# A change to a kernel

A Trainium2 kernel in raw Bass. Each change is traced through the code before it is run; then its result is given, and at the end why.

## The inputs

The reference program's inputs, by name, type and shape:

~~~text
x: float32 [32, 64, 256]
ctx_2048: float32 [32, 64, 256]
L0_attn_w_q: float32 [256, 2048]
L0_attn_b_q: float32 [2048]
L0_attn_w_k: float32 [256, 2048]
L0_attn_b_k: float32 [2048]
L0_attn_w_v: float32 [256, 2048]
L0_attn_b_v: float32 [2048]
L0_attn_w_o: float32 [2048, 256]
L0_attn_b_o: float32 [256]
L0_xattn_w: float32 [256]
L0_xattn_u: float32 [256]
L0_ffn_gate_w: float32 [16, 256]
L0_ffn_expert_up_w: float32 [16, 352, 256]
L0_ffn_expert_down_w: float32 [16, 256, 176]
L0_ffn_shared_up_w: float32 [704, 256]
L0_ffn_shared_down_w: float32 [256, 352]
L1_attn_Wq: float32 [256, 256]
L1_attn_Wk: float32 [256, 256]
L1_attn_Wv: float32 [256, 256]
L1_attn_Wout: float32 [256, 256]
L1_attn_lambda_q1: float32 [8]
L1_attn_lambda_k1: float32 [8]
L1_attn_lambda_q2: float32 [8]
L1_attn_lambda_k2: float32 [8]
L1_attn_rms_weight: float32 [16]
L1_xattn_decay: float32 []
L1_xattn_W_in: float32 [256, 256]
L1_xattn_b_in: float32 [256]
L1_xattn_W_out: float32 [256, 256]
L1_xattn_b_out: float32 [256]
L1_xattn_gamma: float32 [256]
L1_xattn_beta: float32 [256]
L1_ffn_weight: float32 [256, 256]
L1_ffn_rram_variation: float32 [256, 256]
~~~

## The kernel

This version passes the check below. Parts that the changes do not touch are left out, as marked.

~~~python
import numpy as np
import concourse.bass as bass
from concourse import mybir
from contextlib import ExitStack
BATCH, SEQ, DIM = 32, 64, 256
P = 128
KC = DIM // P
TOK = 256
NBLK = BATCH * SEQ // TOK
TC = TOK // P
BB = TOK // SEQ
NEG = -1e38
H0, D0 = 16, 128
GH = 4
# ... lines 15 to 49 left out
def attention_and_wkv(nc, x, ctx_ch, w_qkv, w_o, b_qkv, b_o, wkv_wu, ident_h, mask_h, x_mid):
# ... lines 51 to 55 left out
    with ExitStack() as st:
# ... lines 57 to 85 left out
        qk = sb("qk", [P, 2, GH, 2, TOK])
# ... lines 87 to 268 left out
        def _(pe):
# ... lines 270 to 300 left out
            def scores(n, par):
# ... lines 302 to 306 left out
                for c in range(TC):
                    for hh in range(GH):
                        for s in range(2):
                            t0 = c * P + s * SEQ
                            mm = nc.tensor.matmul(
                                p_score[SEQ * s:SEQ * s + SEQ, c * GH + hh, :],
                                qk[:, par, hh, 0, t0:t0 + SEQ], qk[:, par, hh, 1, t0:t0 + SEQ],
# ... lines 314 to 422 left out
        def _(act):
# ... lines 424 to 433 left out
            def copy_qk(n, g, hh, par):
# ... lines 435 to 438 left out
                for o in range(2):
                    ins = nc.scalar.activation(qk[:, par, hh, o, :],
# ... lines 441 to 732 left out
def experts_and_layer1(nc, x_mid, summary, w_up, w_down, gate, sel_h, w_qk, w_v, w_wo, lambdas,
# ... lines 734 to 739 left out
    with ExitStack() as st:
# ... lines 741 to 760 left out
        circ = sb("circ", [P, P])
# ... lines 762 to 768 left out
        xin = sb("xin", [P, TC, DIM])
        xres = sb("xres", [P, TC, DIM])
        xnm = sb("xnm", [P, TC, DIM])
        xtn = sb("xtn", [P, KC, TOK])
        xt_hi = sb("xt_hi", [P, KC, TOK], f32r)
        xt_lo = sb("xt_lo", [P, KC, TOK], f32r)
        silu = sb("silu", [P, 2, TOK])
        act_w = sb("act_w", [P, 2, 2, TOK])
        lg_t = sb("lg_t", [NEXP, TOK])
        lg = sb("lg", [P, TC, NEXP])
        r2 = sb("r2", [P, 5, TC])
        gpad = sb("gpad", [P, TC, 16])
        grep = sb("grep", [P, TC, 16])
        gtop = sb("gtop", [P, TC, 8])
        gsel = sb("gsel", [P, TC, 8])
        gmask = sb("gmask", [P, TC, 4])
        epad = sb("epad", [P, TC, 24])
        erep = sb("erep", [P, TC, 24])
        etop = sb("etop", [P, TC, 8])
        esel = sb("esel", [P, TC, 8])
        cw = sb("cw", [P, TC, NEXP])
        cw16 = sb("cw16", [P, TC, 3, 32], bf16)
        cw_t = sb("cw_t", [96, TOK], bf16)
        nstat = sb("nstat", [P, 5, TC, 6])
        nmv = sb("nmv", [P, 5, TC, 2])
        nrs = sb("nrs", [P, 5, TC])
        x3 = sb("x3", [P, TC, DIM])
        att = sb("att", [P, TC, DIM])
        xt1 = sb("xt1", [P, KC, TOK])
        bc = sb("bc", [P, TC, DIM])
        rope = sb("rope", [P, 2, TOK])
        q_bd = sb("q_bd", [P, 4, TC, P])
        UW = USUB * SEQ
        work = sb("work", [P, 5 * UW])
        k_bd = work[:, 0:2 * UW].rearrange("p (n a b) -> p n a b", n=2, b=SEQ)
        ex = work[:, 2 * UW:4 * UW].rearrange("p (n a b) -> p n a b", n=2, b=SEQ)
        k_st = work[:, 4 * UW:].rearrange("p (m c b) -> p m c b", m=4, b=SEQ)
        TW = 2 * KC * P
        stage = [work[:, n * 2 * TW:(n + 1) * 2 * TW] for n in range(2)]
        rmx = sb("rmx", [P, 2, USUB])
        rsm = sb("rsm", [P, USUB])
        rin = sb("rin", [P, 2, USUB])
        dif = sb("dif", [P, 2, USUB // 2 * SEQ])
        wt = sb("wt", [P, 2, 2, P])
        v_bd = sb("v_bd", [P, TC, 2, H1 // 2, 32])
        ss = sb("ss", [P, 2 * H1])
        ssr = sb("ssr", [P, 2 * H1])
        keep = sb("keep", [P, 2 * H1])
        xq = sb("xq", [P, TC, DIM], bf16)
        xq_t = sb("xq_t", [P, KC, TOK], bf16)
        xq_a = ex[:, 0, :, :].rearrange("p a b -> p (a b)")
        xq_b = ex[:, 1, :, :].rearrange("p a b -> p (a b)")
        sq = rope[:, :, :].rearrange("p a b -> p (a b)")
        att_t = rope
        x4 = wt[:, :, :, :].rearrange("p a b c -> p a (b c)")
        zn = dif
        p_g = pb("p_g", [P, 2, TOK])
        p_u = pb("p_u", [P, 2, TOK])
        p_c = pb("p_c", [P, 2, TOK])
        p_acc = pb("p_acc", [P, TC, DIM])
        p_s = [pb(f"p_s{n}", [P, 2 * TOK]) for n in range(2)]
        p_m = pb("p_m", [P, 2 * TOK])
        p_o = pb("p_o", [P, TC, DIM])
        names = """d_early f_done f_read f_chain g_read d_const d_w0 d_w1 d_x d_res d_bc d_out s_set set_chain const16 w_hi_done w_lo_done
            pre_done pre_read g_done u_done c_done tanh_done t_done a_done down_done x3_ready
            m_chain l_chain lnv0 lnv1 lnv2 lnv3 lnv4 lnr0 lnr1 lnr2 lnr3 lnr4 xn_ready xt_hi_done
            xt_split exg_done cw_ready n1_ready l_done l_read s_done s_read qk_ready
            kbd_ready inv1_ready scaled dif_ready pv_done o_read abs_done ss_ready
            ssr_ready att_ready xq_ready exp1_done""".split()
        S = {n: sem(n) for n in names}
        LAST = NBLK - 1
        NCONST = 13
        X_T, LG, LG_T, CW_T = range(4)
        NPRE = 4
        T1, VAL, CD, AT_T = 0, 1, 2, 2 + NUNIT
        NL = 3 + NUNIT
        XQ_T, FFN = range(2)
        NF = 2
        WOUT = 4 + NUNIT
        NS = 5 + NUNIT
# ... lines 849 to 858 stand in the diff
            7: [("pre_gate",), ("sum", 6), ("sum", 7), ("pv", 2), ("pv", 3), ("circ", 4), ("circ", 5)],
# ... lines 860 to 867 stand in the diff
            for a in SCHED[p]:
                if a[0] in ("qk", "score", "wout"):
                    SPOS[a] = len(SPOS)
        assert SPOS[("wout",)] == WOUT
        def sequence(i, parts, moe, stage_of, pre_of, end):
            for p in range(NPAIR):
                if "experts" in parts:
                    moe(i, p)
                for what, *args in SCHED[p]:
                    if what.startswith("pre_"):
                        if "prepare" in parts and what in pre_of:
                            pre_of[what](i + 1, *args)
                    elif what.startswith("f_"):
                        if "finish" in parts and what in stage_of:
                            stage_of[what](i - 2, *args)
                    elif "attend" in parts and what in stage_of:
                        stage_of[what](i - 1, *args)
            if "experts" in parts:
                end(i)
        FIRST, SECOND = {"experts", "prepare"}, {"experts", "prepare", "attend"}
        FULL = {"experts", "prepare", "attend", "finish"}
        FINAL = {"experts", "attend", "finish"}
        DRAIN = [{"attend", "finish"}, {"finish"}]
        PRE = [a for p in range(NPAIR) for a in SCHED[p] if a[0].startswith("pre_")]
        UT = [(u // 4, u // 2 % 2, u % 2) for u in range(NUNIT)]
        block = st.enter_context(nc.Block())
        @block.sync
        def _(sp):
            def weights(p):
                w = slice(2 * p, min(2 * p + 2, FT))
                n = (w.stop - w.start) * TW
                wait(sp, S["w_lo_done"], p - 1)
                sp.dma_start(stage[p % 2][:, 0:n], w_up[:, 2 * p * TW:2 * p * TW + n]
                             ).then_inc(S[f"d_w{p % 2}"], 16)
                sp.dma_start(down[:, w, :], w_down[:, w, :]).then_inc(S[f"d_w{p % 2}"], 16)
            sp.dma_start(xin[:, :, :], mid_blk[0]).then_inc(S["d_x"], 16)
            sp.dma_start(ident[:, :], ident_h).then_inc(S["d_early"], 16)
            sp.dma_start(gate_w[:, :, :], gate).then_inc(S["d_early"], 16)
            weights(0)
            sp.dma_start(sel[:, :, :], sel_h).then_inc(S["d_early"], 16)
            weights(1)
            sp.wait_ge(S["xn_ready"], 1)
            sp.dma_start(xin[:, :, :], mid_blk[1]).then_inc(S["d_x"], 16)
            sp.dma_start(xres[:, :, :], mid_blk[0]).then_inc(S["d_res"], 16)
            for p in range(2, NPAIR):
                weights(p)
            for dst, src in ((rope_t, rope_h), (bd_mask, bd_mask_h), (circ, circ_h), (mask16, mask_h),
                             (qk_w, w_qk), (v_w, w_v), (wo_w, w_wo), (rms_c, rms_col)):
                sp.dma_start(dst.ap(), src).then_inc(S["d_const"], 16)
            sp.dma_start(gamma_r[:, :], gamma.partition_broadcast(P)).then_inc(S["d_const"], 16)
            sp.dma_start(beta_r[:, :], beta.partition_broadcast(P)).then_inc(S["d_const"], 16)
            sp.dma_start(lam[:, :, :].rearrange("p a b -> p (a b)"),
                         lambdas.partition_broadcast(P)).then_inc(S["d_const"], 16)
            sp.dma_start(att[:, :, :], w_ffn[:, 0]).then_inc(S["d_const"], 16)
            sp.dma_start(xt1[:, :, :], w_ffn[:, 1]).then_inc(S["d_const"], 16)
            def residual(i):
                sp.wait_ge(S["x3_ready"], i)
                sp.dma_start(xres[:, :, :], mid_blk[i]).then_inc(S["d_res"], 16)
            def store(b):
                sp.wait_ge(S["f_read"], NF * (b + 1))
                sp.dma_start(out_blk[b], bc[:, :, :]).then_inc(S["d_out"], 16)
            def load(i):
                sp.wait_ge(S["xn_ready"], i)
                sp.dma_start(xin[:, :, :], mid_blk[i]).then_inc(S["d_x"], 16)
            def summary_load(b):
                wait(sp, S["d_out"], 16 * b)
                for s in range(2):
                    sp.dma_start(bc[SEQ * s:SEQ * s + SEQ, :, :],
                                 sum_blk[b][s].partition_broadcast(SEQ)).then_inc(S["d_bc"], 16)
            residual(1)
            load(2)
# ... lines 939 to 946 stand in the diff
                store(i - 2)
                if i <= NBLK:
                    summary_load(i - 1)
            sp.wait_ge(S["d_out"], 16 * NBLK)
        @block.gpsimd
        def _(pool):
            pool.memset(half[:, :], -0.5).then_inc(S["s_set"], 1)
            pool.memset(q_bd[:, :, :, :], 0.0).then_inc(S["s_set"], 1)
            pool.memset(v_bd[:, :, :, :, :], 0.0).then_inc(S["s_set"], 1)
            pool.memset(cw16[:, :, :, :], 0.0).then_inc(S["s_set"], 1)
            pool.memset(gpad[:, :, :], -1.0).then_inc(S["s_set"], 1)
            pool.memset(gsel[:, :, :], -1.0).then_inc(S["s_set"], 1)
            pool.memset(epad[:, :, :], -1.0).then_inc(S["s_set"], 1)
            pool.memset(esel[:, :, :], -1.0).then_inc(S["s_set"], 1)
            pool.wait_ge(S["s_set"], 8)
            pool.memset(cw16[:, :, 0, NEXP:NEXP + 1], 1.0).then_inc(S["s_set"], 1)
            def power(n, b):
                pool.wait_ge(S[f"lnv{n}"], b + 1)
                pool.tensor_tensor(nrs[:, n, :], nmv[:, n, :, 1], half[:, 0:TC], ALU.pow
                                   ).then_inc(S[f"lnr{n}"], 1)
            def spread_keys(b, u):
                m, hf, c = UT[u]
                if u % 4 == 0:
                    pool.wait_ge(S["qk_ready"], 4 * b + (2 if m == 0 else 4))
                    if u == 0:
                        wait(pool, S["d_const"], 16 * NCONST)
                if u >= 2:
                    pool.wait_ge(S["s_done"], NS * b + SPOS[("score", u - 2)] + 1)
                else:
                    wait(pool, S["s_done"], NS * b)
                pool.tensor_tensor(
                    k_bd[:, u % 2, :, :],
                    k_st[:, 2 * m + hf, c, :].unsqueeze(1).broadcast_to([P, USUB, SEQ]),
                    bd_mask[:, :].unsqueeze(2).broadcast_to([P, USUB, SEQ]), ALU.mult
                ).then_inc(S["kbd_ready"], 1)
            def scale(b, u):
                pool.wait_ge(S["inv1_ready"], NUNIT * b + u + 1)
                if u >= 2:
                    pool.wait_ge(S["l_done"], NL * b + CD + u - 1)
                else:
                    wait(pool, S["l_done"], NL * b)
                    wait(pool, S["xq_ready"], b)
                pool.tensor_tensor(ex[:, u % 2, :, :], ex[:, u % 2, :, :],
                                   rin[:, u % 2, :].unsqueeze(2).broadcast_to([P, USUB, SEQ]),
                                   ALU.mult).then_inc(S["scaled"], 1)
                pool.wait_ge(S["scaled"], NUNIT * b + u + 1)
                pool.tensor_tensor(dif[:, u % 2, :].rearrange("p (a b) -> p a b", b=SEQ),
                                   ex[:, u % 2, 0:USUB:2, :], ex[:, u % 2, 1:USUB:2, :], ALU.add
                                   ).then_inc(S["dif_ready"], 1)
            def rms(b):
                pool.wait_ge(S["ss_ready"], b + 1)
                pool.tensor_tensor(ssr[:, :], ss[:, :], half[:, :], ALU.pow).then_inc(S["ssr_ready"], 1)
            def sum_stage(b, u):
                scale(b, u)
            def moe(i, p):
                pass
            stages = {"norm1": lambda b: power(1, b), "keys": spread_keys, "sum": sum_stage,
                      "rms": rms, "f_norm_z": lambda b: power(2, b), "f_norm_y": lambda b: power(3, b),
                      "f_norm_x": lambda b: power(4, b)}
            pres = {"pre_norm": lambda b: power(0, b)}
            def end(i):
                pass
            power(0, 0)
            sequence(0, FIRST, moe, stages, pres, end)
            sequence(1, SECOND, moe, stages, pres, end)
            with pool.Fori(2, LAST) as i:
                sequence(i, FULL, moe, stages, pres, end)
            sequence(LAST, FINAL, moe, stages, pres, end)
            for n in range(2):
                sequence(NBLK + n, DRAIN[n], moe, stages, pres, end)
        @block.tensor
        def _(pe):
            tenant = {"last": None}
            def split3(out, l_hi, l_lo, r_hi, r_lo, start, stop):
                nc.tensor.matmul(out, l_hi, r_hi, start=start, stop=False, skip_group_check=True)
                nc.tensor.matmul(out, l_hi, r_lo, start=False, stop=False, skip_group_check=True)
                return nc.tensor.matmul(out, l_lo, r_hi, start=False, stop=stop, skip_group_check=True)
            def bank_free():
                if tenant["last"] is not None:
                    pe.wait_ge(*tenant["last"])
# ... lines 1027 to 1060 left out
            def pre_cw(b):
# ... lines 1062 to 1115 left out
            def qk(b, n):
                m, which = n // 2, n % 2
                pe.wait_ge(S["l_read"], NL * b + T1 + 1)
                bank = s_bank(b, SPOS[("qk", n)])
# ... lines 1120 to 1125 left out
            def val(b):
# ... lines 1127 to 1132 left out
            def score(b, u):
                m, hf, c = UT[u]
                pe.wait_ge(S["kbd_ready"], NUNIT * b + u + 1)
                bank = s_bank(b, SPOS[("score", u)])
# ... lines 1137 to 1141 left out
            def circ_stage(b, u):
                pe.wait_ge(S["dif_ready"], NUNIT * b + u + 1)
                bank_free()
                for q in range(2):
                    mm = nc.tensor.matmul(p_m[:, q * P:q * P + P], dif[:, u % 2, q * P:q * P + P],
                                          circ[:, :], start=True, stop=True)
# ... lines 1148 to 1164 left out
            def wout(b):
# ... lines 1166 to 1192 left out
            stages = {"t1": t1, "qk": qk, "val": val, "score": score, "circ": circ_stage, "pv": pv,
                      "at": attn_t, "wout": wout, "f_xqt": xq_transpose, "f_ffn": ffn}
            pres = {"pre_xt": pre_xt, "pre_gate": pre_gate, "pre_soft": pre_soft, "pre_cw": pre_cw}
            pe.wait_ge(S["d_early"], 16 * 3)
            for what, in PRE:
                if what == "pre_cw":
# ... lines 1199 to 1212 left out
        def _(act):
# ... lines 1214 to 1225 left out
            def pre_cw(b):
# ... lines 1227 to 1245 left out
            def val(b):
# ... lines 1247 to 1255 left out
            def exp1(b, u):
                act.wait_ge(S["s_read"], NS * b + SPOS[("score", u)] + 1)
# ... lines 1258 to 1275 left out
            stages = {"t1": t1, "val": val, "score": exp1, "circ": circ_copy, "rms": rms, "at": at_copy}
            pres = {"pre_xt": pre_xt, "pre_gate": pre_gate, "pre_soft": pre_soft, "pre_cw": pre_cw}
# ... lines 1278 to 1306 left out
        def _(dve):
# ... lines 1308 to 1324 left out
            chains = {}
            def pre_norm(b):
# ... lines 1327 to 1329 left out
                chains["m"] = Chain(dve, S["m_chain"], b, M_STEPS)
                norm(chains["m"], 0, b, xin, xnm, "xn_ready")
            def pre_soft(b):
                ch = chains["m"]
# ... lines 1334 to 1339 left out
            def pre_top(b):
                ch = chains["m"]
# ... lines 1342 to 1384 left out
            def pre_cw(b):
# ... lines 1386 to 1396 left out
                dve.wait_ge(S["u_done"], n + 1)
                dve.wait_ge(S["g_read"], n + 1)
                wait(dve, S["down_done"], NPAIR * i + max(p - 1, 0))
                a = act_w[:, p % 2, 0:w, :]
                nc.vector.tensor_tensor(a, p_u[:, 0:w, :], silu[:, 0:w, :], ALU.mult
                                        ).then_inc(S["t_done"], 1)
                dve.wait_ge(S["c_done"], n + 1)
                dve.wait_ge(S["t_done"], n + 1)
                nc.vector.tensor_tensor(a, p_c[:, 0:w, :], a, ALU.mult).then_inc(S["a_done"], 1)
            def end(i):
                dve.wait_ge(S["down_done"], NPAIR * (i + 1))
                dve.wait_ge(S["d_res"], 16 * (i + 1))
                wait(dve, S["s_read"], NS * i)
                nc.vector.tensor_tensor(x3[:, :, :], p_acc[:, :, :], xres[:, :, :], ALU.add
                                        ).then_inc(S["x3_ready"], 1)
            def norm1(b):
                dve.wait_ge(S["x3_ready"], b + 1)
                wait(dve, S["n1_ready"], b)
                wait(dve, S["l_done"], NL * b)
                chains["l"] = Chain(dve, S["l_chain"], b, L_STEPS)
                norm(chains["l"], 1, b, x3, att, "n1_ready")
            def qk(b, n):
                ch = chains["l"]
                m, which = n // 2, n % 2
                dve.wait_ge(S["s_done"], NS * b + SPOS[("qk", n)] + 1)
                if n == 0:
                    wait(dve, S["s_done"], NS * b)
                else:
                    dve.wait_ge(S["qk_ready"], 4 * b + n)
                dst = rope[:, :, :].rearrange("p o (b t) -> p o b t", t=SEQ)
                bank = p_s[SPOS[("qk", n)] % 2][:, :].rearrange("p (o b t) -> p o b t", o=2, t=SEQ)
                for o in range(2):
                    ins = nc.vector.tensor_tensor(
                        dst[:, o], bank[:, o],
                        rope_t[:, o, :].unsqueeze(1).broadcast_to([P, BB, SEQ]), ALU.mult)
                    if o == 0:
                        ch.also(ins)
                ins.then_inc(S["s_read"], 1)
                dve.wait_ge(S["s_read"], NS * b + SPOS[("qk", n)] + 1)
                if which:
                    wait(dve, S["kbd_ready"], NUNIT * b)
                for hf in range(2):
                    for s in range(2):
                        rows, to = slice(SEQ * hf, SEQ * hf + SEQ), slice(SEQ * s, SEQ * s + SEQ)
                        src = rope[:, :, :].rearrange("p o (c s t) -> p o c s t", c=TC, s=2)
                        o_ap = (k_st[to, 2 * m + hf, :, :] if which
                                else q_bd[to, 2 * m + hf, :, SEQ * s:SEQ * s + SEQ])
                        ins = nc.vector.tensor_tensor(o_ap, src[rows, 0, :, s, :],
                                                      src[rows, 1, :, s, :], ALU.add)
                        if not (hf and s):
                            ch.also(ins)
                ins.then_inc(S["qk_ready"], 1)
            def score(b, u):
                ch = chains["l"]
                dve.wait_ge(S["s_done"], NS * b + SPOS[("score", u)] + 1)
                if u < 2:
                    wait(dve, S["xq_ready"], b)
                wait(dve, S["dif_ready"], NUNIT * b + max(u - 1, 0))
                bank = p_s[SPOS[("score", u)] % 2][:, :].rearrange("p (a b) -> p a b", b=SEQ)
                ch(nc.vector.tensor_reduce(rmx[:, u % 2, :], bank, AX.X, ALU.max))
                nc.vector.tensor_tensor(ex[:, u % 2, :, :], bank,
                                        rmx[:, u % 2, :].unsqueeze(2).broadcast_to([P, USUB, SEQ]),
                                        ALU.subtract).then_inc(S["s_read"], 1)
            def sums(b, u):
                ch = chains["l"]
                dve.wait_ge(S["exp1_done"], NUNIT * b + u + 1)
                wait(dve, S["scaled"], NUNIT * b + max(u - 1, 0))
                ch(nc.vector.tensor_reduce(rsm[:, :], ex[:, u % 2, :, :], AX.X, ALU.add))
                ch(nc.vector.reciprocal(rin[:, u % 2, :], rsm[:, :]))
                nc.vector.tensor_scalar(rin[:, u % 2, 1:USUB:2], rin[:, u % 2, 1:USUB:2],
                                        neg_lam[:, 0:1], None, ALU.mult).then_inc(S["inv1_ready"], 1)
            def rms(b):
                ch = chains["l"]
                dve.wait_ge(S["abs_done"], b + 1)
                ch(nc.vector.tensor_scalar(sq, sq, SUM_LIMIT ** 0.5, None, ALU.min))
                ch(nc.vector.tensor_tensor(sq, sq, sq, ALU.mult))
                ch(nc.vector.tensor_reduce(ss[:, :], sq.rearrange("p (h e) -> p h e", e=16),
                                           AX.X, ALU.add))
                ch.also(nc.vector.tensor_scalar(keep[:, :], ss[:, :], SUM_LIMIT, None, ALU.is_lt))
                ch(nc.vector.tensor_scalar(ss[:, :], ss[:, :], SUM_LIMIT, RMS_SCALE ** -2 / 16,
# ... lines 1477 to 1482 stand in the diff
                a3 = att[:, :, :].rearrange("p c (h e) -> p (c h) e", e=16)
                nc.vector.tensor_tensor(a3, a3, ssr[:, :].unsqueeze(2).broadcast_to([P, 2 * H1, 16]),
                                        ALU.mult).then_inc(S["att_ready"], 1)
            def wout(b):
                dve.wait_ge(S["s_done"], NS * b + WOUT + 1)
                nc.vector.tensor_tensor(x4, x3[:, :, :],
                                        p_s[WOUT % 2][:, :].rearrange("p (c d) -> p c d", c=TC),
                                        ALU.add).then_inc(S["s_read"], 1)
                chains["l"].end()
            def norm_z(b):
                chains["f"] = ch = Chain(dve, S["f_chain"], b, F_STEPS)
                dve.wait_ge(S["s_read"], NS * b + WOUT + 1)
                norm(ch, 2, b, x4, zn, None)
                dve.wait_ge(S["d_bc"], 32 * (b + 1))
                ch(nc.vector.tensor_tensor(zn[:, :, :], zn[:, :, :], bc[:, :, :], ALU.add))
            def norm_y(b):
                ch = chains["f"]
                norm(ch, 3, b, zn, zn, None)
                ch(nc.vector.tensor_tensor(zn[:, :, :], zn[:, :, :],
                                           gamma_r[:, :].unsqueeze(1).broadcast_to([P, TC, DIM]), ALU.mult))
                ch(nc.vector.tensor_tensor(zn[:, :, :], zn[:, :, :],
                                           beta_r[:, :].unsqueeze(1).broadcast_to([P, TC, DIM]), ALU.add))
                ch(nc.vector.tensor_tensor(x4, x4, zn[:, :, :], ALU.add))
            def norm_x(b):
                ch = chains["f"]
                norm(ch, 4, b, x4, zn, None)
                flat = zn[:, :, :].rearrange("p a b -> p (a b)")
                ch.also(nc.vector.tensor_scalar(xq_a, flat, TH_X, SC_X, ALU.is_gt, ALU.mult))
                ch(nc.vector.tensor_scalar(xq_b, flat, -TH_X, SC_X, ALU.is_lt, ALU.mult))
                nc.vector.tensor_tensor(xq[:, :, :].rearrange("p a b -> p (a b)"), xq_a, xq_b,
                                        ALU.subtract).then_inc(S["xq_ready"], 1)
                ch.end()
            def xq_copy(b):
                dve.wait_ge(S["f_done"], NF * b + XQ_T + 1)
                nc.vector.tensor_copy(xq_t[:, :, :].rearrange("p a b -> p (a b)"),
                                      p_m[:, :].bitcast(bf16)[:, 0:KC * TOK]
                                      ).then_inc(S["f_read"], 1)
            def ffn(b):
                dve.wait_ge(S["f_done"], NF * b + FFN + 1)
# ... lines 1522 to 1528 stand in the diff
                dve.wait_ge(S["d_const"], 16 * NCONST)
                ch = Chain(dve, S["set_chain"], 0, 0)
                ch(nc.vector.tensor_tensor(lam[:, 0:2, :], lam[:, 0:2, :], lam[:, 2:4, :], ALU.mult))
                ch(nc.vector.tensor_reduce(lam_s[:, 0:2], lam[:, 0:2, :], AX.X, ALU.add))
                dve.wait_ge(S["const16"], 2)
                ch(nc.vector.tensor_tensor(neg_lam[:, :], lam_s[:, 3:4], lam_s[:, 2:3], ALU.subtract))
                ch(nc.vector.tensor_scalar(neg_lam[:, :], neg_lam[:, :], -LAMBDA_INIT, None, ALU.add))
                ch(nc.vector.tensor_scalar(wo_w[:, :, :], wo_w[:, :, :], rms_c[:, 0:1], 1.0 - LAMBDA_INIT,
                                           ALU.mult, ALU.mult))
                w, r = att[:, :, :], dif[:, :, :]
                ch.also(nc.vector.tensor_scalar(r, w, TH_W, SC_W, ALU.is_gt, ALU.mult))
                ch(nc.vector.tensor_scalar(w, w, -TH_W, SC_W, ALU.is_lt, ALU.mult))
                ch(nc.vector.tensor_tensor(r, r, w, ALU.subtract))
                ch(nc.vector.tensor_tensor(r, r, xt1[:, :, :], ALU.add))
                for n in range(3):
                    ch(nc.vector.tensor_copy(ffn_w[:, n, :, :], r))
                    if n < 2:
                        ch(nc.vector.tensor_tensor(r, r, ffn_w[:, n, :, :], ALU.subtract))
            def weights_lo(p):
                dve.wait_ge(S["w_hi_done"], p + 1)
                w = slice(2 * p, min(2 * p + 2, FT))
                nc.vector.tensor_tensor(up_lo[:, w].rearrange("p a b c d -> p (a b c d)"),
                                        stage[p % 2][:, 0:(w.stop - w.start) * TW],
                                        up_hi[:, w].rearrange("p a b c d -> p (a b c d)").bitcast(f32),
                                        ALU.subtract).then_inc(S["w_lo_done"], 1)
            def moe_first(i, p):
                moe(i, p)
                if p + 2 < NPAIR:
                    weights_lo(p + 2)
            dve.wait_ge(S["s_set"], 9)
            for what, in PRE:
                if what in pres:
                    pres[what](0)
                if what in ("pre_soft", "pre_top"):
                    weights_lo(0 if what == "pre_soft" else 1)
            sequence(0, FIRST, moe_first, stages, pres, end)
            constants()
            sequence(1, SECOND, moe, stages, pres, end)
            with dve.Fori(2, LAST) as i:
                sequence(i, FULL, moe, stages, pres, end)
            sequence(LAST, FINAL, moe, stages, pres, end)
            for n in range(2):
                sequence(NBLK + n, DRAIN[n], moe, stages, pres, end)
def summaries(nc, ctx_tok, decay, reverse, seq_of, w_in, b_in, w_out, b_out, ident_h, summary):
    f32 = mybir.dt.float32
    ALU, ACT, AX = mybir.AluOpType, mybir.ActivationFunctionType, mybir.AxisListType
    NTILE = BATCH * SEQ // P
    with ExitStack() as st:
        def sb(name, shape, dt=f32):
            return st.enter_context(nc.sbuf_tensor("c_" + name, shape, dt))
        def sem(name):
            return st.enter_context(nc.semaphore("c_" + name))
        ctx = sb("ctx", [P, NTILE, DIM])
        lhs = sb("lhs", [P, NTILE, BATCH])
        rev = sb("rev", [P, SEQ])
        ident = sb("ident", [P, P])
        win = sb("win", [P, KC, DIM])
        wout = sb("wout", [P, KC, DIM])
        bias_in = sb("bias_in", [BATCH, DIM])
        bias_out = sb("bias_out", [BATCH, DIM])
        dk = sb("dk", [P, 2])
        kk = sb("kk", [P, SEQ])
        one = sb("one", [P, SEQ])
        g = sb("g", [P, SEQ])
        coeff = sb("coeff", [P, 1])
        total = sb("total", [P, 1])
        rows = sb("rows", [BATCH, DIM])
        cols = sb("cols", [P, KC, BATCH])
        p_sum = st.enter_context(nc.psum_tensor("c_p_sum", [BATCH, 2 * DIM], f32))
        p_t = st.enter_context(nc.psum_tensor("c_p_t", [P, 4 * P], f32))
        d_small, d_ctx, d_bias, d_sum = sem("d_small"), sem("d_ctx"), sem("d_bias"), sem("d_sum")
        ones_set, exp_done, chain = sem("ones_set"), sem("exp_done"), sem("chain")
        weighed, sum_done, rows_ready = sem("weighed"), sem("sum_done"), sem("rows_ready")
        t_done, cols_ready = sem("t_done"), sem("cols_ready")
        block = st.enter_context(nc.Block())
        @block.sync
        def _(sp):
            sp.dma_start(dk[:, 0:1], decay.partition_broadcast(P)).then_inc(d_small, 16)
            sp.dma_start(rev[:, :], reverse).then_inc(d_small, 16)
            sp.dma_start(lhs[:, :, :], seq_of).then_inc(d_small, 16)
# ... lines 1609 to 1611 left out
            sp.dma_start(wout[:, :, :], w_out).then_inc(d_bias, 16)
# ... lines 1613 to 1651 left out
        def _(pe):
# ... lines 1653 to 1659 left out
            for n in range(2):
# ... lines 1661 to 1667 left out
                for k in range(KC):
                    mm = nc.tensor.matmul(p_sum[:, half * DIM:half * DIM + DIM], cols[:, k, :],
                                          (win, wout)[n][:, k, :], start=k == 0, stop=k == KC - 1)
                mm.then_inc(sum_done, 1)
C_INS = ["ctx_tok", "decay", "reverse", "seq_of", "w_in", "b_in", "w_out", "b_out", "ident"]
B_INS = ["w_up", "w_down", "gate", "sel", "w_qk", "w_v", "w_wo", "lambdas", "rms_col", "gamma",
         "beta", "w_ffn", "rope", "bd_mask", "circ", "ident", "mask1"]
A_INS = ["x", "ctx_ch", "w_qkv", "w_o", "b_qkv", "b_o", "wkv_wu", "ident", "mask"]
def lay_out(inputs):
# ... lines 1677 to 1717 left out
    qk = [f["L1_attn_Wq"], f["L1_attn_Wq"][:, swap], f["L1_attn_Wk"], f["L1_attn_Wk"][:, swap]]
    put("w_qk", np.stack([rows(a) for a in qk], axis=1))
# ... lines 1720 to 1736 left out
    circ = (filt * np.cos(2 * np.pi * k * d[:, :, None] / SEQ)).sum(-1) / SEQ
    put("circ", np.kron(np.eye(2), circ).astype(np.float32))
# ... lines 1739 to 1764 left out
~~~

## The check

Each version is built for the chip and then run in the instruction-level simulator with its race detector on. The run must end, and the outputs must be finite and agree with the reference within bounds. A version can fail by a data race, a semaphore race, a deadlock, NaN or inf, wrong values, a read of memory that it has not written, or a refusal by the build. The simulator fills memory that was never written with NaN and refuses most reads of bytes that still belong to an earlier tile. The race detector takes semaphore waits and drains, with what follows from them, as order. Queue order serves between TensorE's matmuls and transposes, except in the row-tile case below; on another engine it does not order a compute instruction's write after an earlier compute instruction's read, whatever the distance. It also counts as data races, when nothing orders them, two engines on one PSUM bank and 32-partition quadrant, reads included; two matmuls from different row tiles of one tiling mode into one bank and quadrant; and two Pool instructions in which different Q7 cores both read or both write the same 16 partitions, the cores being counted from each operand's start partition. A wait on an engine's compute instruction covers its earlier compute instructions. Most reads of SBUF or PSUM bytes last written under another tensor's name are refused, padding included.

## Change 1, to the kernel above

~~~diff
--- before.py
+++ after.py
@@ -849,10 +849,10 @@
         SCHED = {
             0: [("norm1",), ("f_norm_z",)],
             1: [("t1",), ("f_norm_y",)],
-            2: [("f_norm_x",), ("qk", 0), ("qk", 1), ("val",), ("keys", 0), ("keys", 1)],
-            3: [("f_xqt",), ("score", 0), ("score", 1), ("qk", 2), ("qk", 3), ("keys", 2), ("keys", 3)],
-            4: [("f_ffn",), ("sum", 0), ("sum", 1), ("score", 2), ("score", 3), ("keys", 4), ("keys", 5)],
-            5: [("pre_norm",), ("sum", 2), ("sum", 3), ("circ", 0), ("circ", 1),
+            2: [("qk", 0), ("qk", 1), ("val",), ("keys", 0), ("keys", 1), ("f_norm_x",)],
+            3: [("qk", 2), ("qk", 3), ("score", 0), ("score", 1), ("keys", 2), ("keys", 3)],
+            4: [("f_xqt",), ("sum", 0), ("sum", 1), ("score", 2), ("score", 3), ("keys", 4), ("keys", 5)],
+            5: [("pre_norm",), ("sum", 2), ("f_ffn",), ("sum", 3), ("circ", 0), ("circ", 1),
                 ("score", 4), ("score", 5), ("keys", 6), ("keys", 7)],
             6: [("pre_xt",), ("sum", 4), ("sum", 5), ("pv", 0), ("pv", 1), ("circ", 2), ("circ", 3),
                 ("score", 6), ("score", 7)],
@@ -860,8 +860,8 @@
             8: [("pre_soft",), ("pv", 4), ("pv", 5), ("circ", 6), ("circ", 7)],
             9: [("pre_top",), ("pv", 6), ("pv", 7)],
             10: [("rms",)],
-            11: [("at",)],
-            12: [("pre_cw",), ("wout",)],
+            11: [("rms_end",)],
+            12: [("pre_cw",), ("at",), ("wout",)],
         }
         SPOS = {}
         for p in range(NPAIR):
@@ -939,8 +939,8 @@
             summary_load(0)
             with sp.Fori(2, LAST) as i:
                 residual(i)
+                load(i + 1)
                 store(i - 2)
-                load(i + 1)
                 summary_load(i - 1)
             residual(LAST)
             for i in range(LAST, NBLK + 2):
@@ -1477,6 +1477,8 @@
                                            ALU.min, ALU.mult))
                 nc.vector.tensor_scalar(ss[:, :], ss[:, :], 1e-5, None, ALU.add
                                         ).then_inc(S["ss_ready"], 1)
+            def rms_end(b):
+                ch = chains["l"]
                 dve.wait_ge(S["ssr_ready"], b + 1)
                 ch(nc.vector.tensor_tensor(ssr[:, :], ssr[:, :], keep[:, :], ALU.mult))
                 dve.wait_ge(S["o_read"], b + 1)
@@ -1522,7 +1524,7 @@
                 nc.vector.tensor_tensor(bc[:, :, :], p_m[:, :].rearrange("p (c d) -> p c d", c=TC),
                                         x4, ALU.add).then_inc(S["f_read"], 1)
             stages = {"norm1": norm1, "qk": qk, "score": score, "sum": sums, "rms": rms,
-                      "wout": wout, "f_norm_z": norm_z, "f_norm_y": norm_y, "f_norm_x": norm_x,
+                      "rms_end": rms_end, "wout": wout, "f_norm_z": norm_z, "f_norm_y": norm_y, "f_norm_x": norm_x,
                       "f_xqt": xq_copy, "f_ffn": ffn}
             pres = {"pre_norm": pre_norm, "pre_soft": pre_soft, "pre_top": pre_top, "pre_cw": pre_cw}
             def constants():
~~~

### Trace

1. The diff, hunk by hunk.
 - `SCHED` p2: `f_norm_x` goes from first to last. It touches `xq`, `dif` (`zn`), `ex` (`xq_a`, `xq_b`), `wt` (`x4`).
 - p3: `qk` 2 and 3 precede `score` 0 and 1, and `f_xqt` leaves. This touches `SPOS`, `p_s`, `s_done`, `s_read`.
 - p4 gains `f_xqt`; p5 gains `f_ffn` between `sum` 2 and 3 (`p_m`, `bc`, `x4`).
 - p11 holds `rms_end`; p12 is `pre_cw`, `at`, `wout` (`p_m`, `rope`).
 - SP: `load(i + 1)` precedes `store(i - 2)` (`xin`, `d_x`).
 - DVE: `rms` is split at the `ssr_ready` wait, and `rms_end` enters its `stages`.

2. `SPOS`. The loop numbers qk0..qk3 as 0..3, score0 as 4, score1 as 5, score2..7 as 6..11, wout as 12. With NUNIT = 8 (`UT` runs u//4, u//2%2, u%2 over m, hf and c), `WOUT = 4 + NUNIT` = 12, so the assert holds. PE and DVE walk the same list, so `s_done` and `s_read` rise in that order. Score 0 takes bank 4 % 2 = 0 on both engines. ACT's `exp1` and Pool's `spread_keys` index through `SPOS` too. The body of `s_bank` is left out; it receives the position.

3. Can the new p2/p3 order hang? DVE runs qk0, qk1, norm_x, qk2, qk3, score0. Pool runs keys0, keys1, power(4). keys0 needs `qk_ready` 4b+2, given by qk0 and qk1 ahead of norm_x on DVE. norm_x then needs Pool's `lnr4`, after keys1; keys1 needs only `s_done` NS*b. keys2 needs score0, which needs kbd 1 and bank 0, freed by DVE's qk reads. Nothing points backwards.

4. Did qk0 lean on norm_x coming before it? qk0 writes `rope`, last read by PE's `wout` of the previous block; `wait(dve, S["s_done"], NS * b)` covers that. `q_bd` was read by earlier scores, also below NS*b. For `k_st`, qk1 and qk3 have `wait(dve, S["kbd_ready"], NUNIT * b)`. Moving qk2 next to qk1 keeps `qk_ready` ≥ 4b+2 before `rope` is rewritten. norm_x does not touch `rope`.

5. Does norm_x, now late in p2, meet the attention of block b = i-1 in `ex` or `dif`? The first writer of `ex` is score 0 or 1 on DVE, with `wait(dve, S["xq_ready"], b)`: norm_x has run for blocks 0..i-2, which is b increments. Pool writes `dif` in scale 0 and 1 behind `wait(pool, S["xq_ready"], b)`. The first trip i = 2 gives b = 1 and one increment from block 0; i = LAST works alike. On the other side, the previous block's readers of `ex` and `dif` finished before its wout, and norm_z waits `s_read` NS*b + WOUT + 1 on that.

6. `f_ffn` now reads `x4`, which is `wt`, in p5. Which attention stage writes `wt`? The text of `circ_copy` is left out; `wt` is the likely target of circ's result. The visible line is `bank_free()` in `circ_stage` before it writes `p_m`. On PE the p5 order is ffn, circ0, so the tenant before circ0 is ffn, freed when DVE's instruction increments `f_read`. That one instruction reads both `p_m` and `x4`. Any ACT write after circ0's `l_done` is therefore after the read.

7. Deadlock round p5? Pool's scale(b,2) waits `l_done` CD + 1, that is circ0, which waits for DVE's ffn. DVE has sum2 before ffn. sum2 waits `exp1_done` 3 and `scaled` NUNIT*b + 1, both from p4 work. ffn waits PE's f_ffn, after xq_copy in p4. sum3 then waits `scaled` NUNIT*b + 2, units 0 and 1. On DVE only score4 waits `dif_ready` 3, after ffn. Closed.

8. `p_m` tenants. Before: t1, val, xqt, ffn, circ0, circ1, and so on, then at, pre_cw. After: the same until the end, where pre_cw precedes at. pre_cw follows circ7, and at follows pre_cw. At the next trip t1 writes `p_m` after ACT's copy of at; is it ordered if the left-out loop handling names pre_cw? wout multiplies `att_t`, which that ACT copy produces, so PE cannot reach the next t1 soundly without it; wout's own wait is among the left-out lines. FINAL has no `prepare`, so at was already the last tenant there.

9. p12 for `cw_t`: ACT overwrites it after PE's pre_cw, which follows moe(i, 12) on PE. PE's completion covers its earlier matmuls. `att_t` shares `rope` with `sq`; DVE's sq reads end before `ss_ready`, and at needs `att_ready`, later still.

10. `rms` / `rms_end`. The first part ends with `ss_ready`; Pool's p10 `rms` answers with `ssr_ready`. The second part waits b + 1, then multiplies by `keep`, whose writer is ahead in the l chain. `ch = chains["l"]` is taken again, so the step count of the chain is the same at `chains["l"].end()` in wout. `rms_end` is absent from the other engines' stages, and `sequence` skips names not in `stage_of`. Between the halves DVE runs only moe(i, 11), on `silu`, `p_g`, `act_w`, `p_u`, `p_c`. Its inputs come from PE and ACT, neither held by `rms_end` at that point. Next block's Pool write of `ssr` follows `ss_ready`, a later DVE instruction than the `ssr` reads.

11. SP. `load(i + 1)` waits `xn_ready` ≥ i + 1, pre_norm(i), which runs in trip i-1 at p5. `residual(i)` waits `x3_ready` i, at the end of trip i-1. So load never waits on something later than residual did. The load overwrites `xin` only after its reader, and `d_x` has one transfer outstanding at a time. i = 2 loads block 3; i = LAST-1 loads LAST. `store` still precedes `summary_load`, which waits `d_out` before refilling `bc`. pre_norm(i + 1) now needs less of SP than before.

12. `bc` and drains. norm_z(i-2) takes the `bc` loaded by the previous trip's summary_load, and ffn overwrites it later on DVE after the chained add. In DRAIN only attend and finish run, in the same order on every engine.

13. Weighing. No cycle and no unordered pair appears. The riskiest access is the late ffn read of `x4` beside circ0, closed by `bank_free()` waiting `f_read`; next is at as last tenant of `p_m`, resting on wout's need of `att_t`. The forecast is a pass, with a small doubt over the left-out tenant code.

Verdict before the run: it passes the check (chance of passing: 90 in 100).

### Result

The version passed the check.

## Why change 1 passed

A near version deadlocked:

~~~text
DeadlockException: Deadlock detected!
simulate(): machine quiescent with 15 timeline(s) still parked — deadlock:
  Core 0: DVE waits for SP, SP waits for DVE.
  The program has branches, so an instruction said to be still to come may never run.
  Core 0: DVE is stuck at I-8850 (RegisterAlu, just before kernel.py:1310): b_d_x (Sem168) is 48 and must be >= 64. SP I-4291 (DMACopy, kernel.py:931) would add 16, but comes 4 instructions after I-9883, where SP is stuck.
[cut]
~~~

From that version to this one:

~~~diff
--- before.py
+++ after.py
@@ -853,6 +853,6 @@
             3: [("qk", 2), ("qk", 3), ("score", 0), ("score", 1), ("keys", 2), ("keys", 3)],
             4: [("f_xqt",), ("sum", 0), ("sum", 1), ("score", 2), ("score", 3), ("keys", 4), ("keys", 5)],
-            5: [("pre_norm",), ("sum", 2), ("sum", 3), ("circ", 0), ("circ", 1),
-                ("score", 4), ("score", 5), ("keys", 6), ("keys", 7), ("f_ffn",)],
+            5: [("pre_norm",), ("sum", 2), ("f_ffn",), ("sum", 3), ("circ", 0), ("circ", 1),
+                ("score", 4), ("score", 5), ("keys", 6), ("keys", 7)],
             6: [("pre_xt",), ("sum", 4), ("sum", 5), ("pv", 0), ("pv", 1), ("circ", 2), ("circ", 3),
                 ("score", 6), ("score", 7)],
@@ -940,6 +940,6 @@
             with sp.Fori(2, LAST) as i:
                 residual(i)
+                load(i + 1)
                 store(i - 2)
-                load(i + 1)
                 summary_load(i - 1)
             residual(LAST)
~~~

The easiest break is a cycle between SP and DVE in the first loop trip, i = 2. `pre_norm` now stands in p5 ahead of `f_ffn`. There DVE reaches `pre_norm(3)` first, which needs block 3 in `xin`, that is `b_d_x` at 64. `store(0)` on SP waits `f_read` at `NF * (b + 1)` = 2, and the second of those increments comes from DVE's `ffn(0)`, later in that same p5.

With `load(i + 1)` ahead of `store(i - 2)`, SP issues the load of block 3 after `residual(2)`. Its only other wait is `xn_ready` 3, met by `pre_norm(2)` in trip 1. DVE then passes `pre_norm(3)` and reaches ffn, and store follows.

The near version had store before load and `f_ffn` last in p5. Its message fits: `b_d_x` is 48, three loads, and must be 64; the DMA that would add 16 stands behind the point where SP is stuck. That point is likely `store(0)`; the cut message does not name SP's semaphore. Moving `f_ffn` inside p5 leaves it behind `pre_norm`, so by the code that move alone would not break the cycle (not run). In the kernel before the change `f_ffn` was in p4, ahead of `pre_norm`, so store before load was harmless. The rule, that SP's queue issues nothing past an unmet wait, follows from the code and the message.

On a chip. No chip run of this version is shown, and a pass in the simulator leaves that open.

The trace in hindsight. The forecast was right. Step 11 decided it: "pre_norm(i + 1) now needs less of SP than before" is the exact effect. It stops short of the reason, that `store(i - 2)` waits on an ffn which now follows `pre_norm` on DVE. Step 7, the search for a cycle round p5, leaves out `pre_norm` and SP, and step 13 ranks the late ffn read of `x4` and `at` as last tenant of `p_m` as riskiest instead. Step 6 rested on left-out lines for `circ_copy` and for ffn's entry in `tenant`; step 8 for ACT's copy of `at` and wout's wait. The pass settles those doubts for the simulator only.

To carry over. When a stage moves past another on one engine, list the other queues that wait on the moved stage, and check that nothing queued behind that wait feeds the stage now run first.
